# A change to a kernel

A Trainium2 kernel in raw Bass. Each change is traced through the code before it is run; then its result is given, and at the end why.

## The inputs

From the reference program:

~~~python
kernel_name = 'mk_perceiver_d1_seqx_r8_d3f6a2'
~~~

The reference program's inputs, by name, type and shape:

~~~text
x: float32 [1, 128, 512]
ctx_4096: float32 [1, 2048, 512]
mask_BxSxS2_ff0: float32 [1, 128, 2048]
L0_xattn_wq: float32 [512, 4096]
L0_xattn_wk: float32 [512, 1024]
L0_xattn_wv: float32 [512, 1024]
L0_xattn_wo: float32 [4096, 512]
L0_attn_in_proj_w: float32 [18560, 512]
L0_attn_conv_w: float32 [10240, 1, 4]
L0_attn_conv_b: float32 [10240]
L0_attn_dt_bias: float32 [128]
L0_attn_A_log: float32 [128]
L0_attn_D: float32 [128]
L0_attn_norm_weight: float32 [8192]
L0_attn_out_proj_w: float32 [512, 8192]
L0_ffn_weight_quantized: int32 [131072]
L0_ffn_weight_scales: float32 [512, 32]
L0_ffn_weight_zero_points: int32 [512, 32]
L0_ffn_bias: float32 [512]
~~~

## The kernel

This version passes the check below. Parts that the changes do not touch are left out, as marked.

~~~python
from contextlib import ExitStack
import numpy as np
import concourse.bass as bass
from concourse import mybir
F32 = mybir.dt.float32
F32R = mybir.dt.float32r
I32 = mybir.dt.int32
ALU = mybir.AluOpType
ACT = mybir.ActivationFunctionType
X_AXIS = mybir.AxisListType.X
P = 128
DM = 512
KC = DM // P
# ... lines 14 to 16 left out
G = 8
HG = 4
DH = 128
INTER = 8192
CH = INTER // 512
HC = 8
PH = 64
# ... lines 24 to 26 left out
BCC = 4
XT_TILES = INTER // P + 4 * BCC
NG = 8
QG = 32
PAIRS = (slice(0, KC // 2), slice(KC // 2, KC))
HALVES = (slice(0, DM // 2), slice(DM // 2, DM))
# ... lines 33 to 36 left out
def at_least(eng, sem, count):
    if not isinstance(count, int) or count > 0:
        eng.wait_ge(sem, count)
def keep_wait_apart(eng):
    eng.nop(nofuse=True)
def build(nc, x, mask, ctx_t, rope_k_cos, rope_k_sin, rope_q_cos, rope_q_sin, wk, wv, wq, wo, w_dt, w_bc,
          w_hs, w_gate, w_out, conv_w, conv_b, dt_bias, a_log, d_skip, norm_w, q_packed, q_scale, q_zero,
          q_bias, out):
    with ExitStack() as whole:
        def sb(name, shape, dt=F32, scope=whole):
            return scope.enter_context(nc.sbuf_tensor(name, shape, dt))
        xres = sb("xres", [P, DM])
        for_q = ExitStack()
        qx_lo = sb("qx_lo", [P, KC, P], F32R, for_q)
        qx_hi = sb("qx_hi", [P, KC, P], F32R, for_q)
        for_q.close()
        xn = sb("xn", [P, DM])
        bias_bc = sb("bias_bc", [P, DM])
# ... lines 55 to 64 left out
        attn = ExitStack()
        ctx_hi = sb("ctx_hi", [P, KC, SK], F32R, attn)
        ctx_lo = sb("ctx_lo", [P, KC, SK], F32R, attn)
        k_hi = sb("k_hi", [P, SK], F32R, attn)
# ... lines 69 to 76 left out
        third = ExitStack()
# ... lines 78 to 81 left out
        third.close()
        diagonal = ExitStack()
        diag_hi = sb("diag_hi", [P, HG, P], F32R, diagonal)
        diagonal.close()
# ... lines 86 to 92 left out
        arriving = ExitStack()
        wk_raw = sb("wk_raw", [P, KC, DH], F32, arriving)
        wv_raw = sb("wv_raw", [P, KC, DH], F32, arriving)
        wqo_raw = sb("wqo_raw", [P, KC, 512], F32, arriving)
        arriving.close()
# ... lines 98 to 108 left out
        stage = ExitStack()
        ctx_raw = sb("ctx_raw", [P, KB, KC, 512], F32, stage)
        stage.close()
        output = ExitStack()
        sb("probs_of_three", [P, HG - 1, SK], F32, output)
        attn_hi = sb("attn_hi", [P, HG, P], F32R, output)
        attn_lo = sb("attn_lo", [P, HG, P], F32R, output)
        output.close()
        turned = ExitStack()
        probs_r = sb("probs_r", [P, HG, SK], F32R, turned)
        diag_lo = probs_r[:, :, 0:P]
        turned.close()
        probs = sb("probs", [P, HG, SK], F32, attn)
        attn.close()
# ... lines 123 to 132 stand in the diff
        cb = sb("cb", [P, XT_TILES], F32, mam)
        nw = sb("nw", [P, INTER // P], F32, mam)
        d_bc = sb("d_bc", [P, MH], F32, mam)
        dtb_bc = sb("dtb_bc", [P, MH], F32, mam)
        alog_bc = sb("alog_bc", [P, MH], F32, mam)
# ... lines 138 to 156 stand in the diff
        a_dt = sb("a_dt", [P, MH], F32, mam)
        x_dt = sb("x_dt", [P, 2, HC, PH], F32, mam)
        x_skip = sb("x_skip", [P, 2, 512], F32, mam)
        gate = sb("gate", [P, 2, 512], F32, mam)
# ... lines 161 to 167 stand in the diff
        ms = sb("ms", [P, 1], F32, mam)
        ms_eps = sb("ms_eps", [P, 1], F32, mam)
        group_scale = sb("group_scale", [P, 1], F32, mam)
        mam.close()
        bank = [whole.enter_context(nc.psum_tensor(f"bank{i}", [P, 512], F32)) for i in range(8)]
        ring_a = bank[0:4]
        ring_b = bank[4:6]
        pv_bank, oq_bank = bank[6], bank[7]
        inv_sum, inv_lo = oq_bank[:, 0:HG], oq_bank[:, HG:2 * HG]
        dt_bank = bank[1]
        bc_bank = [bank[0], bank[2], bank[3], bank[4]]
# ... lines 179 to 186 stand in the diff
            attn_hi_ready attn_lo_ready ctx_hi_ready ctx_lo_ready wk_hi_ready wk_lo_ready wv_hi_ready wv_lo_ready
            kproj_ready krope_mul krope_add k_hi_ready k_lo_ready qproj_ready qrope_mul qrope_add qT_mm qT_hi_ready
            qT_lo_ready vproj_ready v_copied vT_mm v_hi_ready v_lo_ready scores_ready scores_masked neg_max_ready
            probs_ready pT_mm pt_hi_ready pt_lo_ready pv_ready inv_sum_ready inv_hi_ready inv_lo_ready diag_ready
            bcast_mm bcast_ready attn_out_ready oproj_ready res_added small_in dequant_in dt_in gate_in0 gate_in1
            hs_in0 hs_in1 wout_in0 wout_in1 dt_mm dt_step dt_act neg_a a_dt_ready bc_mm bc_tap bc_tap_added bc_conv
# ... lines 193 to 199 stand in the diff
        first_ctx_in = [whole.enter_context(nc.semaphore(f"first_ctx_in{i}")) for i in range(2)]
        ctx_in = [whole.enter_context(nc.semaphore(f"ctx_in{b}")) for b in range(KB)]
        rope_k_in = [whole.enter_context(nc.semaphore(f"rope_k_in{b}")) for b in range(KB)]
        gate_in, hs_in, wout_in, decay_in = ([s[f"{n}{i}"] for i in range(2)]
                                             for n in ("gate_in", "hs_in", "wout_in", "decay_in"))
        block = whole.enter_context(nc.Block())
        @block.sync
        def _(sp):
# ... lines 208 to 215 left out
            for i, two in enumerate(PAIRS):
# ... lines 217 to 235 left out
            with sp.Fori(2, G) as g:
# ... lines 237 to 244 left out
            sp.wait_ge(s["qproj_ready"], G)
            sp.dma_start(wqo_raw[:, :, :], wo[G - 2]).then_inc(s["wo_in"], 16)
            sp.wait_ge(s["oproj_ready"], G - 1)
            sp.dma_start(wqo_raw[:, :, :], wo[G - 1]).then_inc(s["wo_in"], 16)
            def load_decay(c, slot):
                sp.dma_start(decay[:, slot, :, :].rearrange("p h l -> p (h l)"),
                             decay_rows[c, :].partition_broadcast(P)).then_inc(decay_in[slot], 16)
            sp.wait_ge(s["vproj_ready"], KB * G)
            for i in range(BCC):
                ring, sem = (w_gate_sb, gate_in) if i < 2 else (w_out_sb, wout_in)
# ... lines 255 to 261 left out
            sp.dma_start(w_hs_sb[:, 0, :, :], w_hs[0]).then_inc(hs_in[0], 16)
            sp.dma_start(w_hs_sb[:, 1, :, :], w_hs[1]).then_inc(hs_in[1], 16)
# ... lines 264 to 267 left out
            for i in range(2):
                sp.wait_ge(s["bc_mm"], i + 1)
                sp.dma_start(w_gate_sb[:, i, :, :], w_gate[i]).then_inc(gate_in[i], 16)
            sp.wait_ge(s["step_decay_ready"], 1)
            sp.dma_start(decay_rows.rearrange("c (h l) -> (c h) l", h=HC), step_decay[:, :])\
                .then_inc(s["decay_rows_stored"], 16)
            sp.wait_ge(s["decay_rows_stored"], 16)
            for i in range(2):
                load_decay(i, i)
# ... lines 277 to 306 stand in the diff
            sp.wait_ge(s["out_stored"], 32)
        @block.tensor
        def _(pe):
            def pairs(dst, left_hi, left_lo, right_hi, right_lo, first, last):
                pe.matmul(dst, left_hi, right_hi, start=first, stop=False)
                pe.matmul(dst, left_hi, right_lo, start=False, stop=False)
                return pe.matmul(dst, left_lo, right_hi, start=False, stop=last)
            def transpose_norm(n):
# ... lines 315 to 318 left out
            def first_head(g):
                return isinstance(g, int) and g == 0
# ... lines 321 to 332 left out
            def project_q(g):
                if first_head(g):
                    pe.wait_ge(s["qx_lo_ready"], 1)
                for c in range(KC):
                    if first_head(g) and c == 0:
                        pe.wait_ge(s["first_wq_lo"], 1)
                    elif c == (2 if first_head(g) else 0):
# ... lines 340 to 394 left out
            def transpose_probs(g, t, last_head):
# ... lines 396 to 398 left out
                elif t >= 2:
# ... lines 400 to 406 left out
            def attend(g, last_head):
                for t in range(KT + 2):
# ... lines 409 to 414 left out
                    if t == sum_steps(last_head)[2]:
                        if first_head(g) or not isinstance(g, int):
# ... lines 417 to 452 left out
            with pe.Fori(0, G - 1) as g:
# ... lines 454 to 461 left out
            scores(G - 1)
            attend(G - 1, True)
            pe.wait_ge(s["wo_lo_ready"], G)
            for dst, cols in zip((oq_bank, bank[0]), HALVES):
                for h in range(HG):
                    pe.wait_ge(s["attn_lo_ready"], G + h // 2)
                    last = pairs(dst[:, 0:DM // 2], attn_hi[:, h, :], attn_lo[:, h, :], wqo_hi[:, h, cols],
# ... lines 469 to 476 left out
            def project_transposed(dst, w, done):
                for t in range(4):
                    for c in range(KC):
                        last = pe.matmul(dst[:, t * P:(t + 1) * P], w[:, c, t * P:(t + 1) * P], xnT[:, c, :],
                                         start=c == 0, stop=c == KC - 1)
                last.then_inc(done, 1)
            for i in range(BCC):
                ring, sem = (w_gate_sb, gate_in) if i < 2 else (w_out_sb, wout_in)
                pe.wait_ge(sem[i % 2], 16)
                project_transposed(bc_bank[i], ring[:, i % 2, :, :], s["bc_mm"])
                if i == 1:
                    pe.wait_ge(s["a_dt_ready"], 1)
# ... lines 489 to 502 stand in the diff
                    at_least(pe, s["out_added"], n)
                if isinstance(n, int) and n == CH // 2 - 1:
                    for dst, cols in zip((bank[6], bank[0]), HALVES):
                        for t in range(4):
                            pe.wait_ge(s["ygT_lo_ready"], 4 * (2 * n + i) + t + 1)
                            last = pairs(dst[:, 0:DM // 2], y_gT_hi[:, t, :], y_gT_lo[:, t, :], w_out_hi[:, i, t, cols],
                                         w_out_lo[:, i, t, cols], i == 0 and t == 0, i == 1 and t == 3)
                        if i == 1:
                            last.then_inc(s["out_half_mm"], 1)
                    if i == 0:
                        last.then_inc(s["out_mm"], 1)
                    return
                for t in range(4):
                    last = pairs(bank[6][:, :], y_gT_hi[:, t, :], y_gT_lo[:, t, :], w_out_hi[:, i, t, :],
                                 w_out_lo[:, i, t, :], i == 0 and t == 0, i == 1 and t == 3)
                last.then_inc(s["out_mm"], 1)
            def transpose_hs(n, i):
                c = 2 * n + i
                pe.wait_ge(s["hs_act"], c + 1)
                at_least(pe, s["x_ready"], c)
                for t in range(4):
                    last = pe.transpose(bank[3][:, t * P:(t + 1) * P], hsT[:, i, t, :], ident[:, :])
                last.then_inc(s["hsT_mm"], 1)
            def chunk_step(n, i, first, last_chunk):
                c = 2 * n + i
                if not last_chunk and not (isinstance(n, int) and n == 0):
                    hs_step(n + i, 1 - i)
                if not first:
                    transpose_hs(n, i)
                if first:
                    pe.wait_ge(s["xnT_lo_ready"], 1)
# ... lines 534 to 540 stand in the diff
                                 w_gate_lo[:, i, k, :], k == 0, k == KC - 1)
                last.then_inc(s["gate_mm"], 1)
                if first:
# ... lines 544 to 560 stand in the diff
                last.then_inc(s["ygT_mm"], 1)
            pe.wait_ge(s["bc_tap"], 4)
            pe.wait_ge(s["bc_conv"], 4)
            hs_step(0, 0)
            pe.wait_ge(s["step_decay_ready"], 1)
# ... lines 566 to 572 stand in the diff
            chunk_step(0, 1, False, False)
            with pe.Fori(1, CH // 2 - 1) as n:
                chunk_step(n, 0, False, False)
                chunk_step(n, 1, False, False)
            chunk_step(CH // 2 - 1, 0, False, False)
            chunk_step(CH // 2 - 1, 1, False, True)
            out_step(CH // 2 - 1, 1)
            def transpose_weights(c):
                for o in range(KC):
                    last = pe.transpose(bank[1 + c][:, o * P:(o + 1) * P], weights[:, o, c * P:(c + 1) * P],
# ... lines 583 to 589 left out
            for dst, cols in zip((bank[5], bank[0]), HALVES):
                for c in range(KC):
                    pe.wait_ge(s["wT_ready"], c + 1)
                    last = pe.matmul(dst[:, 0:DM // 2], xnT[:, c, :], wT[:, c, cols], start=c == 0, stop=c == KC - 1)
                last.then_inc(s["ffn_mm"], 1)
        @block.scalar
        def _(act):
# ... lines 597 to 631 left out
            def v_rest(g):
                for b in range(KB - 1):
                    v_high(g, b)
                    if b == 0 and not (isinstance(g, int) and g == 0):
# ... lines 636 to 667 left out
            ctx_high(0, PAIRS[0])
# ... lines 669 to 672 left out
            ctx_high(0, PAIRS[1])
            act.wait_ge(s["wq_in"], 16)
            for two, done in zip(PAIRS, (s["first_wq_hi"], s["wq_hi_ready"])):
                act.activation(wqo_hi[:, two, :], wqo_raw[:, two, :], ACT.Copy).then_inc(done, 1)
            act.wait_ge(ctx_in[1], 16)
            ctx_high(1, PAIRS[0])
            ctx_high(1, PAIRS[1])
# ... lines 680 to 691 left out
            with act.Fori(0, G - 1) as g:
# ... lines 693 to 699 left out
            v_high(G - 1, KB - 1)
            wo_high(G - 1)
            exps(G - 1, True)
            pt_high(G - 1, True)
            for i in range(2):
                act.wait_ge(s["attn_out_ready"], G + i)
# ... lines 706 to 718 left out
            for i in range(BCC):
                act.wait_ge(s["bc_mm"], i + 1)
                for t in range(4):
                    tile = 4 * i + t
                    act.activation(bc_acc[:, tile, :], bc_bank[i][:, t * P:(t + 1) * P], ACT.Identity,
# ... lines 724 to 728 left out
                if i == 2:
                    act.wait_ge(gate_in[0], 32)
                    act.activation(w_gate_hi[:, :, :], w_gate_sb[:, 0, :, :], ACT.Copy)\
                        .then_inc(s["gate_hi_ready"], 1)
            def bc_silu(i):
                act.wait_ge(s["bc_conv"], 4 * (i + 1))
                act.activation(bc_act[:, 4 * i:4 * i + 4, :].rearrange("p t l -> p (t l)"),
                               bc_acc[:, 4 * i:4 * i + 4, :].rearrange("p t l -> p (t l)"), ACT.Silu)\
                    .then_inc(s["bc_act_ready"], 1)
            def gate_high(n, i):
                act.wait_ge(gate_in[i], 16 * n + 32)
# ... lines 740 to 746 stand in the diff
                c = 2 * n + i
                act.wait_ge(s["hs_mm"], c + 1)
# ... lines 749 to 755 stand in the diff
            def silu_step(n, i):
                c = 2 * n + i
                act.wait_ge(s["hs_conv"], 12 * (c + 1))
                if not (isinstance(n, int) and n == 0):
                    act.wait_ge(s["hsT_mm"], c - 1)
                act.activation(hsT[:, i, :, :].rearrange("p t l -> p (t l)"),
# ... lines 762 to 770 stand in the diff
                act.activation(gate[:, i, :], bank[2][:, :], ACT.Silu).then_inc(s["gate_act"], 1)
                if not last_chunk:
                    gate_high(n + i, 1 - i)
                    silu_step(n + i, 1 - i)
                act.wait_ge(s["y_gated"], c + 1)
                if i == 0:
                    at_least(act, s["ms_sum"], n)
                if not (isinstance(n, int) and n == 0 and i == 0):
# ... lines 779 to 781 left out
                act.wait_ge(s["ygT_mm"], c + 1)
                at_least(act, s["out_mm"], c)
                for t in range(4):
                    act.activation(y_gT_hi[:, t, :], ygT_bank(t, last_chunk)[:, t * P:(t + 1) * P], ACT.Identity,
                                   scale=nw[:, bass.ds(4 * c + t, 1)]).then_inc(s["ygT_hi_ready"], 1)
# ... lines 787 to 794 left out
            with act.Fori(1, CH // 2 - 1) as n:
                chunk_act(n, 0, False)
                chunk_act(n, 1, False)
            chunk_act(CH // 2 - 1, 0, False)
            chunk_act(CH // 2 - 1, 1, True)
            for c in range(KC):
                act.wait_ge(s["wT_mm"], c + 1)
                act.activation(wT[:, c, :], bank[1 + c][:, :], ACT.Copy).then_inc(s["wT_ready"], 1)
# ... lines 803 to 806 left out
        def _(dve):
# ... lines 808 to 811 left out
            def layer_norm(n):
# ... lines 813 to 815 left out
                dve.tensor_scalar(xn[:, :], xres[:, :], mean_var[:, 0:1], rstd[:, 0:1], ALU.subtract, ALU.mult)\
                    .then_inc(s["xn_ready"], 1)
            def k_rotate(g, b):
                blk, slot = slice(b * 512, (b + 1) * 512), (b + 1) % 2
                dve.wait_ge(s["kproj_ready"], KB * g + b + 1)
                if b == 0 and not (isinstance(g, int) and g == 0):
# ... lines 822 to 827 left out
                dve.tensor_tensor(rope_a[:, slot, :], ring_a[b][:, :], cos_k[:, blk], ALU.mult)
                dve.tensor_tensor(rope_b[0:64, slot, :], ring_a[b][64:128, :], sin_k[64:128, blk], ALU.mult)
                dve.tensor_tensor(rope_b[64:128, slot, :], ring_a[b][0:64, :], sin_k[0:64, blk], ALU.mult)\
# ... lines 831 to 834 left out
            def q_rotate(g):
# ... lines 836 to 840 left out
                dve.tensor_tensor(rope_a[:, 0, :].rearrange("p (h d) -> p h d", d=DH // 2),
                                  oq_bank[:, :].rearrange("p (h d) -> p h d", d=DH // 2), cos, ALU.mult)
                dve.scalar_tensor_tensor(qb[:, :, 0, :], q[:, :, 1, :], -1.0, sin, ALU.mult, ALU.mult)
                dve.tensor_tensor(qb[:, :, 1, :], q[:, :, 0, :], sin, ALU.mult).then_inc(s["qrope_mul"], 1)
# ... lines 845 to 847 left out
            def q_low(g):
                dve.wait_ge(s["qT_hi_ready"], g + 1)
                dve.tensor_tensor(qT_lo[:, :, :].rearrange("p h t -> p (h t)"), ring_b[0][:, :],
                                  qT_hi[:, :, :].rearrange("p h t -> p (h t)").bitcast(F32), ALU.subtract)\
# ... lines 852 to 859 left out
            def v_low(g, b):
                dve.wait_ge(s["v_hi_ready"], KB * g + b + 1)
                dve.tensor_tensor(v_lo[:, 4 * b:4 * b + 4, :].rearrange("p t d -> p (t d)"), ring_b[b % 2][:, :],
                                  v_hi[:, 4 * b:4 * b + 4, :].rearrange("p t d -> p (t d)").bitcast(F32),
                                  ALU.subtract).then_inc(s["v_lo_ready"], 1)
# ... lines 865 to 883 left out
            def inverse_sums(g, last_head):
# ... lines 885 to 892 left out
                dve.tensor_scalar(inv_hi[:, :], inv_sum, 1.0, None, ALU.mult).then_inc(s["inv_hi_ready"], 1)
                dve.wait_ge(s["inv_hi_ready"], g + 1)
                dve.tensor_tensor(inv_lo, inv_sum, inv_hi[:, :].bitcast(F32), ALU.subtract)\
                    .then_inc(s["inv_lo_ready"], 1)
                dve.wait_ge(s["k_lo_ready"], KB * (g + (1 if last_head else 2)))
                dve.tensor_tensor(diag_hi[:, :, :], ident[:, :].unsqueeze(1).broadcast_to([P, HG, P]),
                                  inv_sum.unsqueeze(2).broadcast_to([P, HG, P]), ALU.mult)
            def inverse_sums_low(g):
                dve.wait_ge(s["inv_lo_ready"], g + 1)
                dve.wait_ge(s["pT_mm"], KT * g + 1)
                dve.tensor_tensor(diag_lo, ident[:, :].unsqueeze(1).broadcast_to([P, HG, P]),
                                  inv_lo.unsqueeze(2).broadcast_to([P, HG, P]), ALU.mult)\
                    .then_inc(s["diag_ready"], 1)
            def pt_low(g, last_head):
                for t in range(KT):
                    dve.wait_ge(s["pt_hi_ready"], KT * g + t + 1)
                    dve.tensor_tensor(pt_lo[t % 3], ring_b[(t + 1) % 2][:, :], pt_hi[t % 3].bitcast(F32), ALU.subtract)\
# ... lines 910 to 914 left out
            def scale_out(g):
                dve.wait_ge(s["bcast_ready"], g + 1)
                dve.wait_ge(s["pv_ready"], g + 1)
                dve.tensor_tensor(probs[:, 1, 0:512], pv_bank[:, :], probs[:, 2, 0:512], ALU.mult)\
# ... lines 919 to 923 left out
            def attn_low(g):
                dve.wait_ge(s["attn_hi_ready"], g + 1)
                dve.tensor_tensor(attn_lo[:, :, :].rearrange("p h t -> p (h t)"), probs[:, 1, 0:512],
                                  attn_hi[:, :, :].rearrange("p h t -> p (h t)").bitcast(F32), ALU.subtract)\
# ... lines 928 to 932 left out
            def ctx_low(b, i, pieces=slice(0, KC)):
                dve.wait_ge(s["ctx_hi_ready"], i)
                dve.tensor_tensor(ctx_lo[:, pieces, b * 512:(b + 1) * 512], ctx_raw[:, b, pieces, :],
                                  ctx_hi[:, pieces, b * 512:(b + 1) * 512].bitcast(F32), ALU.subtract)\
# ... lines 937 to 940 left out
            ctx_low(0, 1, PAIRS[0])
            dve.wait_ge(s["qx_hi_ready"], 1)
            dve.tensor_tensor(qx_lo[:, :, :].rearrange("p c t -> p (c t)"), oq_bank[:, :],
                              qx_hi[:, :, :].rearrange("p c t -> p (c t)").bitcast(F32), ALU.subtract)\
                .then_inc(s["qx_lo_ready"], 1)
            ctx_low(0, 2, PAIRS[1])
            for two, high, low in zip(PAIRS, ("first_wq_hi", "wq_hi_ready"), ("first_wq_lo", "wq_lo_ready")):
                dve.wait_ge(s[high], 1)
                dve.tensor_tensor(wqo_lo[:, two, :], wqo_raw[:, two, :], wqo_hi[:, two, :].bitcast(F32), ALU.subtract)\
                    .then_inc(s[low], 1)
            ctx_low(1, 3, PAIRS[0])
            ctx_low(1, 4, PAIRS[1])
# ... lines 953 to 963 left out
            with dve.Fori(0, G - 1) as g:
# ... lines 965 to 973 left out
            mask_scores(G - 1)
            pt_low(G - 1, True)
            dve.wait_ge(s["bcast_ready"], G)
            dve.wait_ge(s["pv_ready"], G)
            for i in range(2):
                two = slice(256 * i, 256 * (i + 1))
                dve.tensor_tensor(probs[:, 1, two], pv_bank[:, two], probs[:, 2, two], ALU.mult)\
                    .then_inc(s["attn_out_ready"], 1)
            for i in range(2):
                two = slice(2 * i, 2 * i + 2)
                dve.wait_ge(s["attn_hi_ready"], G + i)
                dve.tensor_tensor(attn_lo[:, two, :].rearrange("p h t -> p (h t)"), probs[:, 1, 256 * i:256 * (i + 1)],
                                  attn_hi[:, two, :].rearrange("p h t -> p (h t)").bitcast(F32), ALU.subtract)\
                    .then_inc(s["attn_lo_ready"], 1)
            for half, src in enumerate((oq_bank, bank[0])):
                cols = HALVES[half]
                dve.wait_ge(s["o_half_mm"], half + 1)
                dve.tensor_tensor(xres[:, cols], xres[:, cols], src[:, 0:DM // 2], ALU.add)\
                    .then_inc(s["xres_half_added"], 1)
                half_stats(2, half)
            def digits_of_weights():
                dve.wait_ge(s["dequant_in"], 48)
                dve.tensor_scalar(digits[:, :, :, 0], packed[:, :, :], 15, None, ALU.bitwise_and)\
                    .then_inc(s["digits_ready"], 1)
                dve.tensor_scalar(digits[:, :, :, 1], packed[:, :, :], 4, None, ALU.arith_shift_right)\
                    .then_inc(s["digits_ready"], 1)
            def subtract_zeros(rows):
                dve.wait_ge(s["digits_ready"], 2)
                for o in rows:
                    dve.tensor_tensor(weights[:, o, :].rearrange("p (g k) -> p g k", g=QG),
                                      digits[:, o, :, :].rearrange("p (g k) two -> p g (k two)", g=QG),
                                      zero_sb[:, o, :].unsqueeze(2).broadcast_to([P, QG, DM // QG]), ALU.subtract)\
# ... lines 1006 to 1013 left out
            dve.scalar_tensor_tensor(dt_t[:, 0, :], dt_x[:, :], -1.0, dt_x[:, :], ALU.mult, ALU.min)\
                .then_inc(s["dt_step"], 1)
            dve.wait_ge(s["xnT_hi_ready"], 1)
            dve.tensor_tensor(xnT_lo[:, :, :], xnT[:, :, :], xnT_hi[:, :, :].bitcast(F32), ALU.subtract)\
# ... lines 1018 to 1028 left out
            dve.tensor_tensor(dt_t[:, 2, :], dt_t[:, 2, :], dt[:, :], ALU.mult).then_inc(s["dt_step"], 1)
# ... lines 1030 to 1032 left out
            dve.tensor_tensor(dt_t[:, 2, :], dt_t[:, 2, :], dt_t[:, 1, :], ALU.mult).then_inc(s["dt_step"], 1)
# ... lines 1034 to 1038 left out
            dve.scalar_tensor_tensor(a_dt[:, :], dt[:, :], -1.0, alog_bc[:, :], ALU.mult, ALU.mult)\
# ... lines 1040 to 1042 left out
            def bc_taps(i):
                dve.wait_ge(s["bc_tap"], 4 * (i + 1))
                for k in range(1, TAPS):
                    if k > 1:
                        dve.wait_ge(s["bc_tap_added"], 4 * (2 * i + k - 1))
                    for t in range(4):
                        tile = 4 * i + t
                        dve.scalar_tensor_tensor(
                            bc_acc[:, tile, k:], bc_bank[i][:, t * P:t * P + P - k],
                            cw[:, INTER // P + tile, TAPS - 1 - k:TAPS - k], bc_acc[:, tile, k:], ALU.mult, ALU.add)\
                            .then_inc(s["bc_tap_added" if k < TAPS - 1 else "bc_conv"], 1)
            def scan_decay(n, i):
                dve.wait_ge(decay_in[i], 16 * n + 16)
                for j in range(2):
# ... lines 1057 to 1069 stand in the diff
                dve.wait_ge(s["digits_off"], KC)
                for o in range(KC):
                    last = dve.tensor_tensor(weights[:, o, :].rearrange("p (g k) -> p g k", g=QG),
# ... lines 1073 to 1083 stand in the diff
                    if last_chunk or t == 0:
                        dve.wait_ge(s["ygT_hi_ready"], 4 * c + (2 * (t // 2 + 1) if last_chunk else 4))
                    dve.scalar_tensor_tensor(y_gT_lo[:, t, :], ygT_bank(t, last_chunk)[:, t * P:(t + 1) * P],
                                             nw[:, bass.ds(4 * c + t, 1)], y_gT_hi[:, t, :].bitcast(F32),
                                             ALU.mult, ALU.subtract).then_inc(s["ygT_lo_ready"], 1)
            def conv_step(n, i):
                c = 2 * n + i
                dve.wait_ge(s["hs_tap"], 4 * (c + 1))
                for k in range(1, TAPS):
                    if k > 1:
# ... lines 1094 to 1100 stand in the diff
                dve.wait_ge(s["scale_ready"], n + 1)
                dve.scalar_tensor_tensor(xres[:, :], bank[6][:, :], group_scale[:, 0:1], xres[:, :], ALU.mult, ALU.add)\
                    .then_inc(s["out_added"], 1)
# ... lines 1104 to 1110 stand in the diff
                hs = bank[3][:, :].rearrange("p (h d) -> p h d", h=HC)
                dve.tensor_tensor(x_dt[:, i, :, :], hs, dt[:, bass.ds(HC * c, HC)].unsqueeze(2)
                                  .broadcast_to([P, HC, PH]), ALU.mult)
                dve.tensor_tensor(x_skip[:, i, :].rearrange("p (h d) -> p h d", h=HC), hs,
# ... lines 1115 to 1127 stand in the diff
                dve.wait_ge(s["x_ready"], c + 1)
                dve.tensor_tensor(bank[4][:, :], bank[4][:, :], x_skip[:, i, :], ALU.add).then_inc(s["y_sum"], 1)
                dve.wait_ge(s["y_sum"], c + 1)
                dve.wait_ge(s["gate_act"], c + 1)
                if not first_group:
                    dve.wait_ge(s["ygT_mm"], c - 1)
# ... lines 1134 to 1143 stand in the diff
            conv_step(0, 0)
# ... lines 1145 to 1150 stand in the diff
                chunk_dve(n, 0, False, False)
                chunk_dve(n, 1, False, False)
            chunk_dve(CH // 2 - 1, 0, False, False)
            chunk_dve(CH // 2 - 1, 1, False, True)
            dve.wait_ge(s["scale_ready"], CH // 2)
            for half, src in enumerate((bank[6], bank[0])):
                cols = HALVES[half]
                dve.wait_ge(s["out_half_mm"], half + 1)
                dve.scalar_tensor_tensor(xres[:, cols], src[:, 0:DM // 2], group_scale[:, 0:1], xres[:, cols],
                                         ALU.mult, ALU.add).then_inc(s["xres_half_added"], 1)
# ... lines 1161 to 1166 left out
            for half, src in enumerate((bank[5], bank[0])):
                cols = HALVES[half]
                dve.wait_ge(s["ffn_mm"], half + 1)
                dve.tensor_tensor(xres[:, cols], xres[:, cols], src[:, 0:DM // 2], ALU.add)\
                    .then_inc(s["ffn_added"], 1)
        @block.gpsimd
        def _(pool):
# ... lines 1174 to 1178 left out
            def split_weight(raw, hi, lo, arrived, hi_done, lo_done, g):
# ... lines 1180 to 1183 left out
                pool.tensor_tensor(lo[:, :, :], raw[:, :, :], hi[:, :, :].bitcast(F32), ALU.subtract)\
                    .then_inc(lo_done, 1)
            def k_low(g):
                for b in range(KB):
                    blk = slice(b * 512, (b + 1) * 512)
                    pool.wait_ge(s["k_hi_ready"], KB * g + b + 1)
                    pool.tensor_tensor(k_lo[:, blk], rope_a[:, (b + 1) % 2, :], k_hi[:, blk].bitcast(F32),
                                       ALU.subtract)\
# ... lines 1192 to 1196 left out
            def wqo_low(hi_ready, done, g):
                pool.wait_ge(hi_ready, g + 1)
                pool.tensor_tensor(wqo_lo[:, :, :], wqo_raw[:, :, :], wqo_hi[:, :, :].bitcast(F32), ALU.subtract)\
# ... lines 1200 to 1212 left out
            with pool.Fori(1, G) as g:
                split_wk(g)
                wqo_low(s["wq_hi_ready"], s["wq_lo_ready"], g)
                split_wv(g)
                k_low(g)
                wqo_low(s["wo_hi_ready"], s["wo_lo_ready"], g - 1)
            wqo_low(s["wo_hi_ready"], s["wo_lo_ready"], G - 1)
            norm_scale(2)
            def out_low(n, i):
# ... lines 1222 to 1241 stand in the diff
                pool.wait_ge(s["ms_sum"], n + 1)
                keep_wait_apart(pool)
                pool.tensor_scalar(ms_eps[:, :], ms[:, :], NG / INTER, EPS, ALU.mult, ALU.add)\
                    .then_inc(s["ms_eps_ready"], 1)
                pool.wait_ge(s["ms_eps_ready"], n + 1)
                at_least(pool, s["out_added"], n)
                pool.tensor_tensor(group_scale[:, :], ms_eps[:, :], half_neg[:, :], ALU.pow)\
                    .then_inc(s["scale_ready"], 1)
            pool.wait_ge(s["gate_hi_ready"], 1)
# ... lines 1251 to 1271 stand in the diff
def _rope_tables():
    freq = _F(1.0) / _F(10000.0) ** (np.arange(0, DH, 2, dtype=_F) / _F(DH))
    angle = np.arange(SK, dtype=_F)[:, None] * freq[None, :].astype(_F)
    cos, sin = np.cos(angle.astype(np.float64)), np.sin(angle.astype(np.float64))
    k_cos = np.concatenate([cos.T, cos.T]).astype(_F)
    k_sin = np.concatenate([sin.T, -sin.T]).astype(_F)
    q_scale = 1.0 / np.sqrt(float(DH))
    return k_cos, k_sin, (cos[:P] * q_scale).astype(_F), (sin[:P] * q_scale).astype(_F)
def kernel(**inputs):
# ... lines 1281 to 1286 left out
    gate_end, hs_end, bc_end = INTER, 2 * INTER, 2 * INTER + 2 * G * NS
    k_cos, k_sin, q_cos, q_sin = _rope_tables()
    laid = {
# ... lines 1290 to 1296 left out
        "wo": a["L0_xattn_wo"].reshape(G, HG, DH, DM).transpose(0, 2, 1, 3),
# ... lines 1298 to 1300 left out
        "w_gate": by_input(w_in[:, :gate_end], 512),
        "w_out": a["L0_attn_out_proj_w"].T.reshape(CH, 4, P, DM).transpose(0, 2, 1, 3),
# ... lines 1303 to 1308 left out
        "q_packed": a["L0_ffn_weight_quantized"].reshape(KC, P, DM // 2).transpose(1, 0, 2),
# ... lines 1310 to 1318 left out
    args.append(nc.dram_tensor("out_x", (P, DM), F32, kind="ExternalOutput").ap())
    build(nc, *args)
    r = run_bass_kernel_spmd(nc, [arrays], core_ids=[0])
    return r.results[0]["out_x"].reshape(1, P, DM)
~~~

## The check

Each version is built for the chip and then run in the instruction-level simulator with its race detector on. The run must end, and the outputs must be finite and agree with the reference within bounds. A version can fail by a data race, a semaphore race, a deadlock, NaN or inf, wrong values, a read of memory that it has not written, or a refusal by the build. The simulator fills memory that was never written with NaN and refuses most reads of bytes that still belong to an earlier tile.

## Change 1, to the kernel above

~~~diff
--- before.py
+++ after.py
@@ -123,10 +123,9 @@
         mam = ExitStack()
         arriving = ExitStack()
         w_gate_sb = sb("w_gate_sb", [P, 2, KC, 512], F32, arriving)
-        w_out_sb = sb("w_out_sb", [P, 2, KC, 512], F32, arriving)
         arriving.close()
         w_gate_lo = sb("w_gate_lo", [P, 2, KC, 512], F32R, mam)
-        w_out_lo = sb("w_out_lo", [P, 2, KC, 512], F32R, mam)
+        w_out_sb = sb("w_out_sb", [P, 2, KC, 512], F32, mam)
         w_hs_sb = sb("w_hs_sb", [P, 2, KC, 512], F32, mam)
         w_dt_sb = sb("w_dt_sb", [P, KC, MH], F32, mam)
         cw = sb("cw", [P, XT_TILES, TAPS], F32, mam)
@@ -138,19 +137,23 @@
         scale_sb = sb("scale_sb", [P, KC, QG], F32, mam)
         zero_sb = sb("zero_sb", [P, KC, QG], I32, mam)
         packed = sb("packed", [P, KC, DM // 2], I32, mam)
-        digits = sb("digits", [P, KC, DM // 2, 2], I32, mam)
+        w_out_lo = sb("w_out_lo", [P, 2, KC, 512], F32R, mam)
+        early = ExitStack()
+        digits = sb("digits", [P, KC, DM // 2, 2], I32, early)
+        early.close()
+        wT = sb("wT", [P, KC, DM], F32, mam)
         weights = sb("weights", [P, KC, DM], F32, mam)
-        wT = sb("wT", [P, KC, DM], F32, mam)
         decay = sb("decay", [P, 2, HC, P], F32, mam)
         step_decay = sb("step_decay", [P, P], F32, mam)
         squares = sb("squares", [P, 512], F32, mam)
-        bc_acc = sb("bc_acc", [P, 4 * BCC, P], F32, mam)
-        bc_act = sb("bc_act", [P, 4 * BCC, P], F32, mam)
         w_gate_hi = sb("w_gate_hi", [P, KC, 512], F32R, mam)
+        pre = ExitStack()
+        bc_acc = sb("bc_acc", [P, 4 * BCC, P], F32, pre)
+        bc_act = sb("bc_act", [P, 4 * BCC, P], F32, pre)
+        pre.close()
         w_out_hi = sb("w_out_hi", [P, 2, KC, 512], F32R, mam)
         xnT_hi = sb("xnT_hi", [P, KC, P], F32R, mam)
         xnT_lo = sb("xnT_lo", [P, KC, P], F32R, mam)
-        gm = sb("gm", [P, G, P], F32, mam)
         dt_x = sb("dt_x", [P, MH], F32, mam)
         dt_t = sb("dt_t", [P, 4, MH], F32, mam)
         dt = sb("dt", [P, MH], F32, mam)
@@ -161,7 +164,6 @@
         y = sb("y", [P, 2, 512], F32, mam)
         conv = sb("conv", [P, 2, 4, P], F32, mam)
         hsT = sb("hsT", [P, 2, 4, P], F32, mam)
-        m_t = sb("m_t", [P, 2, HC, P], F32, mam)
         y_gT_hi = sb("y_gT_hi", [P, 4, P], F32R, mam)
         y_gT_lo = sb("y_gT_lo", [P, 4, P], F32R, mam)
         square_sum = sb("square_sum", [P, 2], F32, mam)
@@ -179,8 +181,11 @@
         last_step_bank = bank[1][:, MH:MH + P]
         same_step_bank = bank[7]
         decay_rows = nc.dram_tensor("decay_rows", (CH, HC * P), F32).ap()
+        gm_bank = [bank[1], bank[5]]
         def ygT_bank(t, last_chunk):
-            return bank[3] if last_chunk and t >= 2 else bank[5]
+            return bank[3] if last_chunk and t >= 2 else bank[4]
+        def hs_bank(n, i):
+            return bank[6] if isinstance(n, int) and n == 0 and i == 1 else bank[0]
         names = """consts_ready ones_r_ready x_in mask_in tables_in bias_in wk_in wv_in
             wq_in wo_in out_stored xres_half_added norm_stats norm_agg norm_eps norm_rstd xn_ready xnT_mm xnT_ready
             qx_hi_ready qx_lo_ready first_wq_hi first_wq_lo wq_hi_ready wq_lo_ready wo_hi_ready wo_lo_ready
@@ -193,7 +198,7 @@
             bc_act_ready aT_mm step_decay_ready decay_rows_stored decay_in0 decay_in1 same_step_ready scan_ready g_mm gm_ready
             digits_ready digits_off weights_ready wT_mm wT_ready hs_mm hs_tap hs_conv hs_act hsT_mm x_ready m_ready
             gate_mm gate_act y_mm y_sum y_gated square_ready xnT_hi_ready xnT_lo_ready gate_hi_ready gate_lo_ready
-            first_gate_lo gate_lo_half wout_hi_ready wout_lo_ready last_wout_lo ygT_mm ygT_hi_ready ygT_lo_ready out_mm ms_sum
+            first_gate_lo wout_hi_ready wout_lo_ready ygT_mm ygT_hi_ready ygT_lo_ready out_mm ms_sum
             ms_eps_ready scale_ready out_added ffn_mm ffn_bias ffn_added o_half_mm out_half_mm last_exp
             last_sum_ready""".split()
         s = {n: whole.enter_context(nc.semaphore(n)) for n in names}
@@ -277,30 +282,24 @@
             for i in range(2):
                 sp.wait_ge(s["bc_mm"], i + 3)
                 sp.dma_start(w_out_sb[:, i, :, :], w_out[i]).then_inc(wout_in[i], 16)
-            def refill(n, i, hs, gate, out_w):
+            def refill(n, i, hs):
                 c = 2 * n + i
                 if hs:
                     sp.wait_ge(s["hs_mm"], c + 2)
                     sp.dma_start(w_hs_sb[:, 1 - i, :, :], w_hs[c + 3]).then_inc(hs_in[1 - i], 16)
-                if gate:
-                    sp.wait_ge(s["m_ready"], c + 1)
-                    load_decay(c + 2, i)
-                if gate:
-                    sp.wait_ge(s["gate_mm"], c + 1)
-                    sp.dma_start(w_gate_sb[:, i, :, :], w_gate[c + 2]).then_inc(gate_in[i], 16)
-                if out_w:
-                    sp.wait_ge(s["out_mm"], c)
-                    sp.dma_start(w_out_sb[:, 1 - i, :, :], w_out[c + 1]).then_inc(wout_in[1 - i], 16)
+                sp.wait_ge(s["gate_mm"], c + 1)
+                sp.dma_start(w_gate_sb[:, i, :, :], w_gate[c + 2]).then_inc(gate_in[i], 16)
+                sp.wait_ge(s["wout_lo_ready"], c + 1)
+                sp.dma_start(w_out_sb[:, i, :, :], w_out[c + 2]).then_inc(wout_in[i], 16)
+                sp.wait_ge(s["y_mm"], c + 1)
+                load_decay(c + 2, i)
             sp.wait_ge(s["hs_mm"], 1)
             sp.dma_start(w_hs_sb[:, 0, :, :], w_hs[2]).then_inc(hs_in[0], 16)
-            refill(0, 0, True, True, False)
-            refill(0, 1, True, True, True)
-            with sp.Fori(1, CH // 2 - 2) as n:
-                refill(n, 0, True, True, True)
-                refill(n, 1, True, True, True)
-            refill(CH // 2 - 2, 0, True, True, True)
-            refill(CH // 2 - 2, 1, False, True, True)
-            refill(CH // 2 - 1, 0, False, False, True)
+            with sp.Fori(0, CH // 2 - 2) as n:
+                refill(n, 0, True)
+                refill(n, 1, True)
+            refill(CH // 2 - 2, 0, True)
+            refill(CH // 2 - 2, 1, False)
             for i, cols in enumerate(HALVES):
                 sp.wait_ge(s["ffn_added"], i + 1)
                 sp.dma_start(out[:, cols], xres[:, cols]).then_inc(s["out_stored"], 16)
@@ -489,14 +488,13 @@
                     pe.transpose(last_step_bank, a_dt[:, :], ident[:, :]).then_inc(s["aT_mm"], 1)
             def hs_step(n, i):
                 pe.wait_ge(hs_in[i], 16 * n + 16)
-                if not (isinstance(n, int) and n == 0):
-                    pe.wait_ge(s["hs_conv"], 12 * (2 * n + i - 1))
-                project_transposed(bank[i], w_hs_sb[:, i, :, :], s["hs_mm"])
+                if isinstance(n, int) and n == 1 and i == 0:
+                    pe.wait_ge(s["hs_conv"], 12)
+                elif not (isinstance(n, int) and n == 0):
+                    pe.wait_ge(s["hs_conv"], 12 * (2 * n + i))
+                project_transposed(hs_bank(n, i), w_hs_sb[:, i, :, :], s["hs_mm"])
             def out_step(n, i):
-                if isinstance(n, int) and n == CH // 2 - 1 and i == 1:
-                    pe.wait_ge(s["last_wout_lo"], 2)
-                else:
-                    pe.wait_ge(s["wout_lo_ready"], 2 * n + i + 1)
+                pe.wait_ge(s["wout_lo_ready"], 2 * n + i + 1)
                 if not (isinstance(n, int) and n == CH // 2 - 1):
                     pe.wait_ge(s["ygT_lo_ready"], 4 * (2 * n + i + 1))
                 if i == 0:
@@ -534,7 +532,6 @@
                     pe.wait_ge(s["first_gate_lo"], 1)
                 else:
                     pe.wait_ge(s["gate_lo_ready"], c)
-                    pe.wait_ge(s["gate_lo_half"], c)
                 at_least(pe, s["gate_act"], c)
                 for k in range(KC):
                     last = pairs(bank[2][:, :], xnT_hi[:, k, :], xnT_lo[:, k, :], w_gate_hi[:, k, :],
@@ -544,17 +541,15 @@
                     transpose_hs(n, i)
                     hs_step(1, 0)
                 pe.wait_ge(s["x_ready"], c + 1)
-                pe.wait_ge(s["m_ready"], c + 1)
-                at_least(pe, s["y_gated"], c)
+                pe.wait_ge(s["m_ready"], 2 * c + 2)
+                at_least(pe, s["ygT_lo_ready"], 4 * c)
                 for h in range(HC):
-                    last = pe.matmul(bank[4][:, h * PH:(h + 1) * PH], m_t[:, i, h, :], x_dt[:, i, h, :],
+                    last = pe.matmul(bank[4][:, h * PH:(h + 1) * PH], decay[:, i, h, :], x_dt[:, i, h, :],
                                      start=True, stop=True)
                 last.then_inc(s["y_mm"], 1)
                 if not first:
                     out_step(n + i - 1, 1 - i)
                 pe.wait_ge(s["y_gated"], c + 1)
-                if not (isinstance(n, int) and n == 0 and i == 0):
-                    pe.wait_ge(s["ygT_lo_ready"], 4 * c)
                 for t in range(4):
                     last = pe.transpose(ygT_bank(t, last_chunk)[:, t * P:(t + 1) * P], y[:, i, t * P:(t + 1) * P],
                                         ident[:, :])
@@ -566,7 +561,7 @@
             hs_step(0, 1)
             pe.wait_ge(s["bc_act_ready"], BCC)
             for g in range(G):
-                last = pe.matmul(bank[5 + g // 4][:, (g % 4) * P:(g % 4 + 1) * P], bc_act[:, g, :], bc_act[:, 8 + g, :],
+                last = pe.matmul(gm_bank[g // 4][:, (g % 4) * P:(g % 4 + 1) * P], bc_act[:, g, :], bc_act[:, 8 + g, :],
                                  start=True, stop=True)
             last.then_inc(s["g_mm"], 1)
             chunk_step(0, 0, True, False)
@@ -740,7 +735,9 @@
                 act.activation(w_gate_hi[:, :, :], w_gate_sb[:, i, :, :], ACT.Copy).then_inc(s["gate_hi_ready"], 1)
             def out_high(n, i):
                 act.wait_ge(wout_in[i], 16 * n + 32)
-                if not (isinstance(n, int) and n == 0):
+                if isinstance(n, int) and n == 0:
+                    act.wait_ge(s["g_mm"], 1)
+                else:
                     act.wait_ge(s["out_mm"], 2 * n + i - 1)
                 act.activation(w_out_hi[:, i, :, :], w_out_sb[:, i, :, :], ACT.Copy).then_inc(s["wout_hi_ready"], 1)
             def tap_step(n, i):
@@ -749,7 +746,7 @@
                 if not (isinstance(n, int) and n == 0):
                     act.wait_ge(s["hs_act"], c - 1)
                 for t in range(4):
-                    act.activation(conv[:, i, t, :], bank[i][:, t * P:(t + 1) * P], ACT.Identity,
+                    act.activation(conv[:, i, t, :], hs_bank(n, i)[:, t * P:(t + 1) * P], ACT.Identity,
                                    bias=cb[:, bass.ds(4 * c + t, 1)],
                                    scale=cw[:, bass.ds(4 * c + t, 1), 3:4].rearrange("p a b -> p (a b)"))\
                         .then_inc(s["hs_tap"], 1)
@@ -762,9 +759,9 @@
                                conv[:, i, :, :].rearrange("p t l -> p (t l)"), ACT.Silu).then_inc(s["hs_act"], 1)
             def chunk_act(n, i, last_chunk):
                 c = 2 * n + i
+                out_high(n, i)
                 if not last_chunk:
                     tap_step(n + i, 1 - i)
-                out_high(n, i)
                 act.wait_ge(s["gate_mm"], c + 1)
                 if not (isinstance(n, int) and n == 0):
                     act.wait_ge(s["y_gated"], c - 1)
@@ -1057,13 +1054,18 @@
                     heads = decay[:, i, 4 * j:4 * j + 4, :].rearrange("p h l -> p (h l)")
                     dve.tensor_tensor_scan(heads, heads, same_step_bank[:, :], 0.0, ALU.mult, ALU.max)\
                         .then_inc(s["scan_ready"], 1)
+            def decay_products(n, i):
+                for j in range(2):
+                    heads = decay[:, i, 4 * j:4 * j + 4, :].rearrange("p h l -> p (h l)")
+                    dve.wait_ge(s["scan_ready"], 2 * (2 * n + i) + j + 1)
+                    dve.tensor_tensor(heads, heads, gm_bank[j][:, :], ALU.mult).then_inc(s["m_ready"], 1)
             for i in range(BCC):
                 bc_taps(i)
             def make_gm():
                 dve.wait_ge(s["g_mm"], 1)
                 for j in range(2):
-                    dve.tensor_tensor(gm[:, 4 * j:4 * j + 4, :],
-                                      bank[5 + j][:, :].rearrange("p (g l) -> p g l", g=4),
+                    dve.tensor_tensor(gm_bank[j][:, :].rearrange("p (g l) -> p g l", g=4),
+                                      gm_bank[j][:, :].rearrange("p (g l) -> p g l", g=4),
                                       upper[:, :].unsqueeze(1).broadcast_to([P, 4, P]), ALU.mult)\
                         .then_inc(s["gm_ready"], 1)
             def scale_weights():
@@ -1073,11 +1075,6 @@
                                              weights[:, o, :].rearrange("p (g k) -> p g k", g=QG),
                                              scale_sb[:, o, :].unsqueeze(2).broadcast_to([P, QG, DM // QG]), ALU.mult)
                 last.then_inc(s["weights_ready"], 1)
-            def gate_low(n, i):
-                dve.wait_ge(s["gate_hi_ready"], 2 * n + i + 1)
-                dve.tensor_tensor(w_gate_lo[:, i, PAIRS[1], :], w_gate_sb[:, i, PAIRS[1], :],
-                                  w_gate_hi[:, PAIRS[1], :].bitcast(F32), ALU.subtract)\
-                    .then_inc(s["gate_lo_ready"], 1)
             def ygT_low(n, i, last_chunk=False):
                 c = 2 * n + i
                 for t in range(4):
@@ -1094,7 +1091,7 @@
                         dve.wait_ge(s["hs_conv"], 12 * c + 4 * (k - 1))
                     for t in range(4):
                         w = cw[:, bass.ds(4 * c + t, 1), TAPS - 1 - k:TAPS - k].rearrange("p a b -> p (a b)")
-                        dve.scalar_tensor_tensor(conv[:, i, t, k:], bank[i][:, t * P:t * P + P - k], w,
+                        dve.scalar_tensor_tensor(conv[:, i, t, k:], hs_bank(n, i)[:, t * P:t * P + P - k], w,
                                                  conv[:, i, t, k:], ALU.mult, ALU.add).then_inc(s["hs_conv"], 1)
             def add_group(n):
                 dve.wait_ge(s["out_mm"], 2 * (n + 1))
@@ -1104,7 +1101,6 @@
                 dve.wait_ge(s["out_added"], n + 1)
             def chunk_dve(n, i, first_group, last_chunk):
                 c = 2 * n + i
-                last_but_one = isinstance(n, int) and n == CH // 2 - 1 and i == 0
                 dve.wait_ge(s["hsT_mm"], c + 1)
                 if not first_group:
                     dve.wait_ge(s["y_mm"], c - 1)
@@ -1115,13 +1111,7 @@
                                   d_bc[:, bass.ds(HC * c, HC)].unsqueeze(2).broadcast_to([P, HC, PH]), ALU.mult)\
                     .then_inc(s["x_ready"], 1)
                 if last_chunk:
-                    ygT_low(n, 0)
-                    add_group(n - 1)
                     scale_weights()
-                    dve.wait_ge(s["wout_hi_ready"], CH)
-                    dve.tensor_tensor(w_out_lo[:, 1, PAIRS[1], :], w_out_sb[:, 1, PAIRS[1], :],
-                                      w_out_hi[:, 1, PAIRS[1], :].bitcast(F32), ALU.subtract)\
-                        .then_inc(s["last_wout_lo"], 1)
                 else:
                     conv_step(n + i, 1 - i)
                 dve.wait_ge(s["y_mm"], c + 1)
@@ -1134,10 +1124,8 @@
                     dve.wait_ge(s["square_ready"], c - 1)
                 dve.tensor_tensor(y[:, i, :], bank[4][:, :], gate[:, i, :], ALU.mult).then_inc(s["y_gated"], 1)
                 if not last_chunk:
-                    gate_low(n + i, 1 - i)
                     scan_decay(n + i, 1 - i)
-                if last_but_one:
-                    return
+                    decay_products(n + i, 1 - i)
                 ygT_low(n, i, last_chunk)
                 if i == 0 and not first_group:
                     add_group(n - 1)
@@ -1145,6 +1133,8 @@
             make_gm()
             dve.wait_ge(s["same_step_ready"], 1)
             scan_decay(0, 0)
+            dve.wait_ge(s["gm_ready"], 2)
+            decay_products(0, 0)
             chunk_dve(0, 0, True, False)
             chunk_dve(0, 1, True, False)
             with dve.Fori(1, CH // 2 - 1) as n:
@@ -1222,20 +1212,10 @@
                 pool.wait_ge(s["wout_hi_ready"], 2 * n + i + 1)
                 pool.tensor_tensor(w_out_lo[:, i, :, :], w_out_sb[:, i, :, :], w_out_hi[:, i, :, :].bitcast(F32),
                                    ALU.subtract).then_inc(s["wout_lo_ready"], 1)
-            def decay_products(n, i):
-                c = 2 * n + i
-                if isinstance(n, int) and n == 0 and i == 0:
-                    pool.wait_ge(s["gm_ready"], 2)
-                elif not (isinstance(n, int) and n == 0):
-                    pool.wait_ge(s["y_mm"], c - 1)
-                pool.wait_ge(s["scan_ready"], 2 * c + 2)
-                pool.tensor_tensor(m_t[:, i, :, :], decay[:, i, :, :], gm[:, :, :], ALU.mult)\
-                    .then_inc(s["m_ready"], 1)
-            def gate_low_half(n, i):
+            def gate_low(n, i):
                 pool.wait_ge(s["gate_hi_ready"], 2 * n + i + 1)
-                pool.tensor_tensor(w_gate_lo[:, i, PAIRS[0], :], w_gate_sb[:, i, PAIRS[0], :],
-                                   w_gate_hi[:, PAIRS[0], :].bitcast(F32), ALU.subtract)\
-                    .then_inc(s["gate_lo_half"], 1)
+                pool.tensor_tensor(w_gate_lo[:, i, :, :], w_gate_sb[:, i, :, :], w_gate_hi[:, :, :].bitcast(F32),
+                                   ALU.subtract).then_inc(s["gate_lo_ready"], 1)
             def group_norm(n):
                 pool.wait_ge(s["square_ready"], 2 * (n + 1))
                 pool.tensor_tensor(ms[:, :], square_sum[:, 0:1], square_sum[:, 1:2], ALU.add).then_inc(s["ms_sum"], 1)
@@ -1251,21 +1231,17 @@
             pool.tensor_tensor(w_gate_lo[:, 0, :, :], w_gate_sb[:, 0, :, :], w_gate_hi[:, :, :].bitcast(F32),
                                ALU.subtract).then_inc(s["first_gate_lo"], 1)
             def chunk_pool(n, i):
-                decay_products(n, i)
                 if i == 0 and not (isinstance(n, int) and n == 0):
                     group_norm(n - 1)
                 out_low(n, i)
-                gate_low_half(n + i, 1 - i)
+                gate_low(n + i, 1 - i)
             chunk_pool(0, 0)
             chunk_pool(0, 1)
             with pool.Fori(1, CH // 2 - 1) as n:
                 chunk_pool(n, 0)
                 chunk_pool(n, 1)
             chunk_pool(CH // 2 - 1, 0)
-            decay_products(CH // 2 - 1, 1)
-            pool.wait_ge(s["wout_hi_ready"], CH)
-            pool.tensor_tensor(w_out_lo[:, 1, PAIRS[0], :], w_out_sb[:, 1, PAIRS[0], :],
-                               w_out_hi[:, 1, PAIRS[0], :].bitcast(F32), ALU.subtract).then_inc(s["last_wout_lo"], 1)
+            out_low(CH // 2 - 1, 1)
             group_norm(CH // 2 - 1)
             norm_scale(3)
 _F = np.float32
~~~

### Trace

1. The hunks in order.
   - SBUF list: `w_out_sb` now lives in `mam`, `w_out_lo` is a separate buffer after `packed`, and `digits` shares bytes with `wT`. `bc_acc`/`bc_act` share bytes with `w_out_hi`. `gm` and `m_t` go.
   - Banks: `gm_bank` = banks 1 and 5, `ygT_bank` = bank 4 (bank 3 for the last chunk's t>=2), `hs_bank` = bank 0 (bank 6 for chunk 1).
   - Names: `gate_lo_half` and `last_wout_lo` go.
   - SP: `refill` is rewritten.
   - PE: waits in `hs_step`, `out_step` and `chunk_step`; y reads `decay`; g writes `gm_bank`.
   - ACT: `out_high` gains `g_mm` and precedes `tap_step`.
   - DVE: gains `decay_products`, `make_gm` works in place, loses `gate_low`, and the last-chunk special cases go.
   - Pool: whole `gate_low`, no products, plain `out_low(CH // 2 - 1, 1)`.

2. SBUF. Per partition, `w_out_lo` adds 16384 B and the digits/wT sharing saves 8192. The bc/w_out_hi sharing saves 16384, `gm` 4096 and `m_t` 8192, so the net is 20480 B less. `w_gate_sb`, `w_out_sb`, `w_hs_sb` and everything through `packed` keep their addresses (0, 16384, 32768, ...), so the early DMAs land where they did. The shifted buffers are written only after attention. DVE's digits stand after its `o_half_mm` waits, ACT's bc tiles after `bc_mm`, and the decay DMA after `decay_rows_stored`.

3. Does `w_out_hi` overwrite live bc data? Both bc buffers are 16*128*4 = 8192 B, exactly under `w_out_hi`. For n=0, `out_high` waits `act.wait_ge(s["g_mm"], 1)`. The PE's g matmuls wait `bc_act_ready` BCC, and the silus behind it waited `bc_conv`. All readers of `bc_acc` and `bc_act` are therefore complete for slots 0 and 1. The later branch waits `out_mm` >= c-1, so out_step(c-2) has finished with that slot.

4. Does `wT` overwrite live digits? ACT writes `wT` after `wT_mm`, that is after transposing weights completed under `weights_ready`. `scale_weights` waits `digits_off` KC. Closed.

5. `w_out` path. `w_out_lo` no longer aliases the raw buffer, so `refill` may load w_out[c+2] on `wout_lo_ready` >= c+1: Pool has read slot i, and Pool waited for ACT's read through `wout_hi_ready`. Pool overwrites `w_out_lo` slot i for chunk c after `wout_hi_ready` >= c+1; that ACT copy waited `out_mm` >= c-1, so the PE's read of chunk c-2 is over. For c=14 and 15 `out_low` runs twice, giving `wout_lo_ready` 15 and 16, which `out_step` awaits.

6. `gate_low` on Pool. It writes `w_gate_lo[:, i]` over `w_gate_sb[:, i]`, element for element, as the printed `first_gate_lo` operation does. Chunk c awaits `gate_hi_ready` >= c+1; PE awaits `gate_lo_ready` >= c, one increment per chunk from 1. The refill waits `gate_mm` >= c+1. The next write of `w_gate_hi` follows ACT's `gate_mm` wait, which follows Pool's read. The operands are all SBUF, so Pool may take them.

7. `refill` counts. Fori(0,6) gives c=0..11, then c=12 and 13. At c=0: w_hs[3] on `hs_mm` 2, w_gate[2] on `gate_mm` 1, w_out[2], and decay 2 on `y_mm` 1. At c=12, w_hs[15]. At c=13, w_gate[15], w_out[15] and decay 15, with no hs load. Every index is in range and covered. Each semaphore's next DMA follows the consumer's wait: `decay_in` goes through scan, `m_ready` and `y_mm`; `wout_in` through ACT and Pool. No two transfers share a count.

8. Decay in place. DVE scans chunk c, and `decay_products` waits `scan_ready` 2c+j+1 before multiplying. Chunk 0 awaits 1 and 2, chunk 15 awaits 31 and 32. PE awaits `m_ready` 2c+2. Half j holds heads 4j..4j+3 and `gm_bank[j]` holds groups 4j..4j+3, the same pairing as the old `gm`. The multiply has one PSUM input; `make_gm` has one PSUM input and an fp32 PSUM output, which the Trainium skill's PSUM page allows on VectorE. The RAW on the product in bank is closed by `gm_ready` 2; the skill warns that the DRAIN alone would not order it.

9. Bank 1 at the start: can the g matmuls overwrite `dt_bank` or `last_step_bank` before they are read? PE passes `step_decay_ready` >= 1 before `hs_step(0, 1)`, which the old code wrote to bank 1 at that same place. The reading lines are left out. Their completion is carried by `a_dt_ready` and `step_decay_ready` as far as the printed names show. No later write under either name is printed.

10. hs banks. Chunk 0 is in bank 0 and chunk 1 in bank 6. Chunk 2 awaits `hs_conv` 12, enough since bank 0's previous user was chunk 0. Chunk 3 in the loop (n=1, i=1) awaits 36, and chunk 15 awaits 180: all earlier convolutions. `conv_step` itself awaits ACT's taps, so ACT has left the bank as well. `tap_step(0, 1)` and `conv_step(0, 1)` pick bank 6 since n is the integer 0. `out_step(0,0)` writes bank 6 in chunk 1 after `transpose_hs`, which awaited `hs_act` 2, hence `hs_conv` 24. At the end, `out_step(7,0)` writes bank 0 after `hs_act` 16, so chunk 15's hs is consumed.

11. Bank 4 now holds y and then ygT. PE transposes after `y_gated` c+1, when DVE has read y. The next y matmul awaits `ygT_lo_ready` 4(c+1) in the next chunk (`4 * c` there); `ygT_low` follows `ygT_hi_ready`, so both readers are done. ACT and DVE collision: for ordinary chunks DVE waits for all four ACT pieces. In the last chunk it waits 62 before bank 4, while ACT works in bank 3, then 64. No simultaneous access to one bank.

12. The tail. `transpose_weights(0)` writes bank 1 and FFN writes bank 5; PE has passed `m_ready` 32, so gm reads are over. Bank 4 is rewritten after `ygT_lo_ready` 64 in `out_step(7,1)`. `chunk_dve(7,0)` no longer returns early: it performs `ygT_low(14)` and `add_group(6)`, which feeds `out_added` 7, awaited by `out_step(7,0)`.

13. Is there a cycle? For chunk c:
    - ACT's `out_high` needs `out_mm` c-1, issued in PE chunk c-1, and w_out[c] from refill(c-2).
    - PE's hs for c+1 needs conv c, which is in DVE's chunk c-1 before its `y_mm` wait.
    - PE's y(c) needs `ygT_lo_ready` 4c, at the end of DVE chunk c-1. That needs ACT's ygT copies of c-1, which need `ygT_mm` c from PE chunk c-1, and `out_mm` c-1.
    - DVE's `scan_decay` for c needs refill(c-2), gated by `y_mm` c-1.
    - Pool's `group_norm(n-1)` before `out_low(2n)` needs `square_ready` 2n from ACT chunk 2n-1, whose gate weights Pool split in the previous step.
    - DVE's `add_group(n-1)` needs `out_mm` 2n from PE chunk 2n, issued before that chunk's ygT transposes.
    At start, `out_high(0,0)` needs `g_mm`, which needs only `hs_step(0,1)` and the bc silus, not ACT's later tap. Every edge points back, so there is no cycle.

14. Weighing. No fault was found in ordering, counts, legality or space. The riskiest new access is bank 4 serving both y and ygT, closed by `at_least(pe, s["ygT_lo_ready"], 4 * c)`. Next is `w_out_hi` over the bc buffers, closed by the `g_mm` wait. What remains open is only the left-out readers of bank 1. A pass is forecast.

Verdict before the run: it passes the check (chance of passing: 88 in 100).

### Result

The version passed the check. It also gave the right result on a Trainium2 chip.

## Why change 1 passed

A near version failed with a data race:

~~~text
RaceCondition: Single-core race (core 0)
WRITE(w_dt_sb) without proper synchronization with prior op READ(k_hi) which is PE instruction #2245, but this WRITE is only synchronized with PE instructions through #2238. The current op is SDMA packets on HWDGE queue of SP (qSPDynamicHW) engines 0,1,2,3,4,5,6,7,8,9,10,11,12,13,14,15 (#53 on engine 0).
Prior Instruction I-843 :  PE Matmult out=[dt.float32@bank0_set:[[512, 128], [1, 512]]] in=[dt.float32r@k_hi_set:[[2048, 128], [1, 512]], dt.float32r@qT_lo_set:[[512, 128], [1, 128]]] start_tensor_calc=False stop_tensor_calc=True tile_size=(128, 128) tile_position=(0, 0)  update:S[scores_ready]++1
[cut]
~~~

From that version to this one:

~~~diff
--- before.py
+++ after.py
@@ -127,5 +127,4 @@
         w_gate_lo = sb("w_gate_lo", [P, 2, KC, 512], F32R, mam)
         w_out_sb = sb("w_out_sb", [P, 2, KC, 512], F32, mam)
-        w_out_lo = sb("w_out_lo", [P, 2, KC, 512], F32R, mam)
         w_hs_sb = sb("w_hs_sb", [P, 2, KC, 512], F32, mam)
         w_dt_sb = sb("w_dt_sb", [P, KC, MH], F32, mam)
@@ -139,4 +138,5 @@
         zero_sb = sb("zero_sb", [P, KC, QG], I32, mam)
         packed = sb("packed", [P, KC, DM // 2], I32, mam)
+        w_out_lo = sb("w_out_lo", [P, 2, KC, 512], F32R, mam)
         early = ExitStack()
         digits = sb("digits", [P, KC, DM // 2, 2], I32, early)
~~~

The easiest place to break was the address of the early-loaded weights. SP issues those loads behind `sp.wait_ge(s["vproj_ready"], KB * G)`, while PE still has `scores(G - 1)` to run, which reads `k_hi`.

In the passing list, `w_gate_lo` and `w_out_sb` take 16384 B each, so `w_hs_sb` starts at 32768 and `w_dt_sb` at 49152. The message's `k_hi` row of 2048 elements gives SK = 2048, so `ctx_hi` and `ctx_lo` take 32768 B each and `k_hi` starts at 65536. This assumes that both regions share a base, which the message bears out. `w_dt_sb` therefore lies in `ctx_lo`, last needed by the projections.

The near version put `w_out_lo` before `w_hs_sb`. That moved `w_dt_sb` up 16384 B to 65536, onto `k_hi`. The message names this pair: `WRITE(w_dt_sb)` against PE #2245, synchronised only through #2238. The `w_dt_sb` DMA line is left out, so its wait is likely the `vproj_ready` one.

Placing `w_out_lo` after `packed` keeps the addresses; its own writer, Pool's `out_low`, waits `wout_hi_ready`, long after the scores. The rule, from the message, is that a write to reused bytes must be ordered after the last reader.

The trace in hindsight. The forecast was right. Step 2 decided it: `w_gate_sb` through `packed` "keep their addresses", so the early DMAs stay off `k_hi`; step 14 nevertheless ranked bank 4 as riskiest.

Step 13 is false twice. `g_mm` "needs only `hs_step(0,1)` and the bc silus": PE also passes `bc_tap` 4, `bc_conv` 4, `hs_step(0, 0)` and `step_decay_ready` first. Pool split chunk 2n-1's gate weights "in the previous step": that was `chunk_pool` 2n-2, two calls before 2n. Neither makes a cycle.

Step 14's "only the left-out readers of bank 1" is false too: step 13's `square_ready` producer and step 2's call of `digits_of_weights` are also left out. The result settles those doubts for the simulator, and the chip run gave the right result.

To carry over. When a buffer is inserted in a stack-allocated list whose bytes were used by an earlier phase, recompute the offset of every later buffer that a DMA fills early, and check whether its wait covers the last reader of the bytes it now lands on.
